# A change to a kernel

A Trainium2 kernel in Tile for eight cores. Each change is traced through the code before it is run; then its result is given, and at the end why.

## The reference

~~~python
import numpy as np
import jax
import jax.numpy as jnp
def _softmax(x, axis=-1):
    return jax.nn.softmax(x, axis=axis)
def _gelu(x):
    return jax.nn.gelu(x, approximate=True)
def _silu(x):
    return jax.nn.silu(x)
def _sigmoid(x):
    return jax.nn.sigmoid(x)
def _layernorm(x, axis=-1, eps=1e-05):
    m = jnp.mean(x, axis=axis, keepdims=True)
    v = jnp.var(x, axis=axis, keepdims=True)
    return (x - m) / jnp.sqrt(v + eps)
def _scatter_add(tgt, idx, src, axis=0):
    return tgt.at[idx].add(src)
def _segment_sum(src, seg, n):
    return jax.ops.segment_sum(src, seg, n)
kernel_name = 'mk_rec_standalone_d1_rec_r8_3d0e9f'
def setup_float32(seed: int=0):
    np.random.seed(seed)
    _w = jnp.asarray
    def _rec_inputs():
        import jax
        import jax.numpy as jnp
        _rk = jax.random.key(0)
        r_inputs = -0.000520686 + 1.00062 * jax.random.normal(jax.random.fold_in(_rk, 1), (512, 256), jnp.float32)
        return r_inputs
    r_inputs = _rec_inputs()
    def _L0_rec_setup():
        import jax, jax.numpy as jnp
        import numpy as np
        NUM_FIELDS = 32
        EMBED_DIM = 64
        CIN_UNITS = [128, 128, 128]
        BATCH = 1024
        key = jax.random.key(0)
        ks = jax.random.split(key, 9)
        inputs = jax.random.normal(ks[0], (BATCH, NUM_FIELDS * EMBED_DIM), dtype=jnp.float32)
        W1 = jax.random.normal(ks[1], (CIN_UNITS[0], NUM_FIELDS * NUM_FIELDS), dtype=jnp.float32) * 0.02
        b1 = jax.random.normal(ks[2], (CIN_UNITS[0],), dtype=jnp.float32) * 0.02
        W2 = jax.random.normal(ks[3], (CIN_UNITS[1], NUM_FIELDS * CIN_UNITS[0]), dtype=jnp.float32) * 0.02
        b2 = jax.random.normal(ks[4], (CIN_UNITS[1],), dtype=jnp.float32) * 0.02
        W3 = jax.random.normal(ks[5], (CIN_UNITS[2], NUM_FIELDS * CIN_UNITS[1]), dtype=jnp.float32) * 0.02
        b3 = jax.random.normal(ks[6], (CIN_UNITS[2],), dtype=jnp.float32) * 0.02
        fc_W = jax.random.normal(ks[7], (1, sum(CIN_UNITS)), dtype=jnp.float32) * 0.02
        fc_b = jax.random.normal(ks[8], (1,), dtype=jnp.float32) * 0.02
        return {'inputs': inputs, 'W1': W1, 'b1': b1, 'W2': W2, 'b2': b2, 'W3': W3, 'b3': b3, 'fc_W': fc_W, 'fc_b': fc_b}
    _L0_rec_all = _L0_rec_setup()
    _L0_rec_in = {k: v for k, v in _L0_rec_all.items() if k in ('W1', 'b1', 'W2', 'b2', 'W3', 'b3', 'fc_W', 'fc_b')}
    del _L0_rec_all
    return {'r_inputs': r_inputs, 'L0_rec_W1': _L0_rec_in['W1'], 'L0_rec_b1': _L0_rec_in['b1'], 'L0_rec_W2': _L0_rec_in['W2'], 'L0_rec_b2': _L0_rec_in['b2'], 'L0_rec_W3': _L0_rec_in['W3'], 'L0_rec_b3': _L0_rec_in['b3'], 'L0_rec_fc_W': _L0_rec_in['fc_W'], 'L0_rec_fc_b': _L0_rec_in['fc_b']}
def reference_float32(r_inputs, L0_rec_W1, L0_rec_b1, L0_rec_W2, L0_rec_b2, L0_rec_W3, L0_rec_b3, L0_rec_fc_W, L0_rec_fc_b):
    import jax
    import jax.numpy as jnp
    def _L0_rec_ref(inputs, W1, b1, W2, b2, W3, b3, fc_W, fc_b):
        import jax, jax.numpy as jnp
        import numpy as np
        NUM_FIELDS = 32
        EMBED_DIM = 64
        CIN_UNITS = [128, 128, 128]
        BATCH = 1024
        X0 = inputs.reshape(-1, NUM_FIELDS, EMBED_DIM)
        Xi = X0
        pools = []
        for W, b in ((W1, b1), (W2, b2), (W3, b3)):
            out_ch = W.shape[0]
            m = Xi.shape[1]
            Wr = W.reshape(out_ch, NUM_FIELDS, m)
            Xi = jnp.einsum('bhd,bmd,ohm->bod', X0, Xi, Wr) + b[None, :, None]
            pools.append(Xi.sum(axis=-1))
        concat = jnp.concatenate(pools, axis=-1)
        return concat @ fc_W.T + fc_b
    y = _L0_rec_ref(r_inputs, L0_rec_W1, L0_rec_b1, L0_rec_W2, L0_rec_b2, L0_rec_W3, L0_rec_b3, L0_rec_fc_W, L0_rec_fc_b)
    return y
_drawn_inputs = setup_float32
def setup_float32(seed=0):
    import zlib
    import numpy as np
    out = dict(_drawn_inputs(seed))
    spreads = {}
    factors = {}
    for name, (base, spread) in spreads.items():
        noise = np.random.default_rng([zlib.crc32(name.encode()), seed]).standard_normal(out[name].shape)
        drawn = base * np.exp(spread * noise) if base else spread * noise
        out[name] = jnp.asarray(drawn.astype(out[name].dtype))
    for name, factor in factors.items():
        out[name] = (out[name] * factor).astype(out[name].dtype)
    return out
def setup_inputs():
    return {k: jnp.asarray(v).astype(jnp.bfloat16) for k, v in setup_float32(0).items()}
def reference(**inputs):
    out = reference_float32(**{k: v.astype(jnp.float32) for k, v in inputs.items()})
    return jax.tree.map(lambda v: v.astype(jnp.bfloat16), out)
~~~

## The kernel

This version passes the check below.

~~~python
import struct
from concourse import bass, mybir
from concourse.ap import AP
BF = mybir.dt.bfloat16
F32 = mybir.dt.float32
ALU = mybir.AluOpType
ACTF = mybir.ActivationFunctionType
ENG = mybir.EngineType
GROUPS = [list(range(8))]
ONE_PAIR = struct.unpack("f", struct.pack("I", 0x3F803F80))[0]
def input_shard_spec():
    m = ("core_a", "core_b", "hbm")
    return {
        "r_inputs": (m, None),
        "L0_rec_W1": (m, None),
        "L0_rec_b1": (m,),
        "L0_rec_W2": (None, m),
        "L0_rec_W3": (None, m),
    }
def window(view, start, dims):
    return AP(view.tensor, view.offset + start, [list(view.ap[0])] + [list(d) for d in dims])
def kernel(tc, ins, outs):
    nc = tc.nc
    x, w1, w2, w3 = (ins[k] for k in ("r_inputs", "L0_rec_W1", "L0_rec_W2", "L0_rec_W3"))
    fcw, fcb = ins["L0_rec_fc_W"], ins["L0_rec_fc_b"]
    b1, b2, b3 = ins["L0_rec_b1"], ins["L0_rec_b2"], ins["L0_rec_b3"]
    with (
        tc.sbuf_pool(name="sb", bufs=1) as sb,
        tc.psum_pool(name="psA", bufs=5) as psA,
        tc.psum_pool(name="ps", bufs=1) as ps,
        nc.allow_non_contiguous_dma(reason="small vectors"),
        tc.manual_schedule(engines={ENG.PE, ENG.DVE, ENG.Activation, ENG.SP, ENG.Pool}),
    ):
        w3s = sb.tile([128, 4, 128], BF, name="w3s")
        w2s = sb.tile([128, 4, 128], BF, name="w2s")
        w1z = sb.tile([16, 3072], BF, name="w1z")
        XD = sb.tile([128, 512], BF, name="XD")
        X0e = sb.tile([128, 512], BF, name="X0e")
        B = sb.tile([128, 512], BF, name="B")
        ones = sb.tile([128, 128], BF, name="ones")
        idh = sb.tile([128, 2, 32], BF, name="idh")
        idw = sb.tile([128, 2, 128], BF, name="idw")
        P = sb.tile([128, 4, 32, 4], BF, name="P")
        E = sb.tile([128, 5, 32, 4], BF, name="E")
        ws = sb.tile([128, 5, 32, 4], BF, name="ws")
        wd = sb.tile([128, 128], BF, name="wd")
        fc3 = sb.tile([128, 1], BF, name="fc3")
        b2c = sb.tile([128, 1], BF, name="b2c")
        b3c = sb.tile([128, 1], BF, name="b3c")
        LB = sb.tile([128, 129], BF, name="LB")
        dm = sb.tile([128, 512], BF, name="dm")
        x1 = sb.tile([128, 4, 129], F32, name="x1")
        sel = sb.tile([128, 2], F32, name="sel")
        v3m = sb.tile([128, 2, 4], BF, name="v3m")
        v3r = sb.tile([128, 4, 4, 4, 2], BF, name="v3r")
        v3d = sb.tile([128, 4], BF, name="v3d")
        v3t = sb.tile([128, 97], BF, name="v3t")
        zx = sb.tile([128, 65], BF, name="zx")
        w1m = sb.tile([128, 5, 16], BF, name="w1m")
        w1t = sb.tile([128, 8, 5, 16], BF, name="w1t")
        cm = sb.tile([128, 128], BF, name="cm")
        clm = sb.tile([128, 2, 128], BF, name="clm")
        Cf = sb.tile([128, 4, 128], BF, name="Cf")
        Cb = sb.tile([128, 4, 128], BF, name="Cb")
        cs = [sb.tile([128, 2, 128], BF, name=f"cs{k}") for k in range(2)]
        fcbb = sb.tile([2, 1], BF, name="fcbb")
        ym = sb.tile([2, 4], BF, name="ym")
        ya = sb.tile([2, 8, 4], BF, name="ya")
        ysum = sb.tile([128, 4], F32, name="ysum")
        seen = sb.tile([1, 1], F32, name="seen")
        junk = sb.tile([128, 4, 129], BF, name="junk")
        pid = nc.vector.partition_id()
        xv = x.rearrange("(b h4) (hh d) -> (h4 hh) b d", b=8, hh=4)
        nc.gpsimd.dma_start(out=fc3[:], in_=fcw[:, 256:384].rearrange("a p -> p a"))
        nc.sync.dma_start(out=w3s[:].rearrange("p a b -> p (a b)"), in_=w3[:, :])
        nc.sync.dma_start(out=w1z[:].rearrange("m (u k) -> m u k", u=3),
                          in_=w1[:, :].unsqueeze(1).to_broadcast([16, 3, 1024]))
        nc.sync.dma_start(out=X0e[0:32, :].rearrange("p (b d) -> p b d", b=8), in_=xv)
        nc.vector.memset(ones[:].bitcast(F32), ONE_PAIR)
        nc.vector.memset(wd[:], 0.0)
        nc.vector.memset(dm[:, 0:128], 0.0)
        nc.gpsimd.memset(ws[:].rearrange("m t h q -> m (t h q)").bitcast(F32), 0.0)
        nc.gpsimd.affine_select(out=idh[:], in_=ones[:, 0:64].rearrange("p (u j) -> p u j", u=2),
                                pattern=[[0, 2], [-1, 32]], compare_op=ALU.is_equal,
                                fill=0.0, base=0, channel_multiplier=1)
        nc.vector.memset(dm[:, 128:512], 0.0)
        nc.scalar.activation(junk[0:1, 0, 0:1], dm[0:1, 0:1], ACTF.Copy)
        nc.sync.dma_start(out=wd[0:16, 64:65], in_=b1.rearrange("(p a) -> p a", a=1))
        nc.sync.dma_start(out=w2s[:].rearrange("p a b -> p (a b)"), in_=w2[:, :])
        nc.sync.dma_start(out=XD[0:32, :].rearrange("p (b d) -> p b d", b=8), in_=xv)
        nc.sync.dma_start(out=v3t[:, 96:97], in_=fcw[:, 128:256].rearrange("a p -> p a"))
        idf = idh[:].rearrange("p u j -> p (u j)")
        nc.vector.memset(X0e[64:128, :].bitcast(F32), ONE_PAIR)
        nc.vector.tensor_copy(E[:, 4], window(idf, 0, [[1, 32], [0, 4]]))
        nc.vector.tensor_copy(E[:, 0:4], window(idf, 1, [[4, 4], [1, 32], [1, 4]]))
        nc.scalar.activation(X0e[32:64, :].rearrange("p (a b) -> p a b", a=4),
                             ones[32:64].unsqueeze(1).to_broadcast([32, 4, 128]), ACTF.Copy)
        nc.vector.tensor_scalar(E[:, 3, :, 3:4], E[:, 3, :, 3:4], 0.5, None, ALU.mult)
        nc.vector.memset(XD[64:128, :].bitcast(F32), ONE_PAIR)
        nc.sync.dma_start(out=b2c[:], in_=b2.rearrange("(p a) -> p a", a=1))
        nc.sync.dma_start(out=b3c[:], in_=b3.rearrange("(p a) -> p a", a=1))
        x1ps = ps.tile([128, 4, 128], F32, name="x1ps")
        x1all = x1ps[:].rearrange("p a b -> p (a b)")
        misc = ps.tile([128, 320], F32, name="misc")
        cps = ps.tile([128, 512], F32, name="cps")
        def keep_busy(n):
            for _ in range(n):
                nc.tensor.matmul(x1ps[:, 0], dm[:, 0:128], dm[:, 0:128], start=False, stop=False)
        with tc.collective(replica_groups=GROUPS, sems=6,
                           shared_outs=[v3t[:, 0:64], w1t[:], Cf[:], Cb[:], LB[0:64, 0:128], ya[:]]) as cc:
            sv, sw, sc, sd, sl, sy = cc.sems
            wide = idw[:].rearrange("p u j -> p (u j)")
            nc.gpsimd.affine_select(out=idw[:], in_=ones[:].unsqueeze(1).to_broadcast([128, 2, 128]),
                                    pattern=[[0, 2], [-1, 128]], compare_op=ALU.is_equal,
                                    fill=0.0, base=0, channel_multiplier=1)
            XX = [sb.tile([128, 512], BF, name=f"xx{t}") for t in range(4)]
            def pick(k, cols=slice(0, 512)):
                A = psA.tile([128, cols.stop - cols.start], F32, name="A")
                nc.tensor.matmul(A[:], E[:, k].rearrange("p h q -> p (h q)"), X0e[:, cols], start=True, stop=True)
                return A
            for _ in range(2):
                nc.tensor.matmul(x1ps[:, 0], dm[:, 0:128], dm[:, 0:128], start=True, stop=True)
            for k in range(2):
                nc.tensor.matmul(x1all, dm[:, 0:128], dm[:], start=True, stop=k < 1)
            keep_busy(1)
            def rows(r):
                return w1z[:, 32 * r:32 * r + 512].rearrange("m (a b) -> m a b", b=32)[:, :, 0:16]
            nc.gpsimd.tensor_copy(wd[0:16, 32:64], window(w1z[:], 2048, [[33, 32]]))
            nc.vector.tensor_copy(rows(17), rows(48))
            wst = ws[0:16].rearrange("m t h q -> m t q h")
            nc.vector.tensor_add(wst[:, 0:3], window(w1z[:], 1, [[4, 3], [1, 4], [33, 32]]),
                                 window(w1z[:], 1056, [[128, 3], [32, 4], [33, 32]]))
            nc.scalar.activation(wst[:, 4], window(w1z[:], 1440, [[32, 4], [33, 32]]), ACTF.Copy)
            nc.vector.tensor_copy(P[:], window(wide, 7, [[16, 4], [4, 32], [3, 4]]))
            nc.vector.memset(v3t[:, 64:96], 0.0)
            nc.vector.memset(zx[:, 0:64], 0.0)
            nc.vector.memset(LB[64:128, :], 0.0)
            nc.vector.memset(LB[0:64, 128:129], 0.0)
            nc.sync.dma_start(out=LB[64:65, 0:128], in_=fcw[0:1, 0:128])
            nc.sync.dma_start(out=fcbb[:], in_=fcb.rearrange("(p a) -> p a", a=1).to_broadcast([2, 1]))
            for i in range(4):
                nc.tensor.matmul(misc[:, i:i + 1], w3s[:, i, :], fc3[:], start=True, stop=True)
            nc.scalar.activation(v3m[:], misc[:, 0:4].unsqueeze(1).to_broadcast([128, 2, 4]), ACTF.Copy)
            nc.scalar.activation(wst[:, 3], window(w1z[:], 13, [[1, 4], [33, 32]]), ACTF.Copy)
            iv = cc.remote_dma_broadcast_einops(v3t[:, 0:64].rearrange("p (u r f) -> p u r f", u=2, r=8), v3m[:],
                                                remote_sem=sv, repeat="R p u f -> S p u R f")
            cc.wait_inc(sv, iv, acquire=[v3t[:, 0:64]])
            nc.gpsimd.tensor_mul(XD[32:64, :], X0e[0:32, :], X0e[0:32, :])
            lo, hi = slice(0, 256), slice(256, 512)
            keep_busy(1)
            nc.tensor.matmul(x1ps[:, 0, 0:40], dm[:, 0:128], dm[:, 0:40], start=False, stop=False)
            B0, B1 = pick(4, lo), pick(4, hi)
            nc.scalar.activation(B[:, 0:256], B0[:], ACTF.Copy)
            A0 = psA.tile([128, 512], F32, name="A")
            def pick_a0(c):
                nc.tensor.matmul(A0[:, c], E[:, 0].rearrange("p h q -> p (h q)"), X0e[:, c], start=True, stop=True)
            pick_a0(slice(0, 192))
            Wp = psA.tile([128, 5, 16], F32, name="A")
            I16 = idh[:, 0, 0:16]
            wsf = ws[:].rearrange("m t h q -> m t (h q)")
            for t in range(3):
                nc.tensor.matmul(Wp[:, t], wsf[:, t], I16, start=True, stop=True)
            for t in (4, 3):
                nc.tensor.matmul(Wp[:, 3], wsf[:, t], I16, start=t == 4, stop=t == 3)
            nc.tensor.matmul(Wp[:, 4], wd[:], I16, start=True, stop=True)
            nc.scalar.activation(w1m[:], Wp[:], ACTF.Copy)
            pick_a0(slice(192, 512))
            nc.scalar.activation(B[:, 256:512], B1[:], ACTF.Copy)
            nc.scalar.activation(zx[:, 64:65], fc3[:], ACTF.Copy)
            iw = cc.remote_dma_broadcast_einops(w1t[:].rearrange("p r t m -> p r (t m)"),
                                                w1m[:].rearrange("p t m -> p (t m)"),
                                                remote_sem=sw, repeat="R p f -> S p R f")
            cc.wait_inc(sw, iw, acquire=[w1t[:]])
            v = v3t[:, bass.ds(pid * 4 + 1, 34)]
            nc.vector.tensor_copy(v3r[:], window(v, 0, [[1, 4], [1, 4], [4, 4], [15, 2]]))
            nc.vector.tensor_copy(v3d[:], v3t[:, bass.ds(pid * 4, 4)])
            for c in (lo, hi):
                nc.vector.tensor_mul(XX[0][:, c], A0[:, c], B[:, c])
            A1l = cps[:, hi]
            nc.tensor.matmul(A1l, E[:, 1].rearrange("p h q -> p (h q)"), X0e[:, lo], start=True, stop=True)
            for i in range(4):
                nc.tensor.matmul(cps[32 * i:32 * i + 32, 0:128], v3r[:, i].rearrange("p q t w -> p (q t w)"), w2s[:, i, :],
                                 start=True, stop=True, tile_position=(0, 32 * i))
            for i in range(4):
                nc.tensor.matmul(misc[32 * i:32 * i + 32, 192:320], v3d[:, i:i + 1].to_broadcast([128, 32]),
                                 w2s[:, i, :], start=True, stop=True, tile_position=(0, 32 * i))
            for i in range(4):
                nc.tensor.matmul(misc[32 * i:32 * i + 32, 64:192], v3t[:, 96:97].to_broadcast([128, 32]), w2s[:, i, :],
                                 start=True, stop=True, tile_position=(0, 32 * i))
            A1h = psA.tile([128, 2, 128], F32, name="A")
            for k in range(2):
                nc.tensor.matmul(A1h[:, k], E[:, 1].rearrange("p h q -> p (h q)"), X0e[:, 256 + 128 * k:384 + 128 * k],
                                 start=True, stop=True)
            A2l, A2h = pick(2, lo), pick(2, hi)
            A3l, A3h = pick(3, lo), pick(3, hi)
            nc.scalar.activation(cm[:], cps[:, 0:128], ACTF.Copy)
            for sem, X, w in ((sd, Cb, 1), (sc, Cf, 0)):
                ic = cc.remote_dma_broadcast_einops(
                    X[:], cm[w:128:2], remote_sem=sem, repeat="R (p t) m -> S (R p) t m", sizes={"t": 4})
                cc.wait_inc(sem, ic, acquire=[X[:]])
            nc.scalar.activation(clm[:].rearrange("p x m -> p (x m)"), misc[:, 64:320], ACTF.Copy)
            il = cc.remote_dma_broadcast_einops(LB[0:64, 0:128], clm[0:128:32], remote_sem=sl,
                                                repeat="R h x m -> S (x R h) m")
            cc.wait_inc(sl, il, acquire=[LB[0:64, 0:128]])
            a1 = sb.tile([128, 256], BF, name="a1")
            nc.scalar.activation(a1[:], A1h[:].rearrange("p a b -> p (a b)"), ACTF.Copy)
            nc.vector.tensor_mul(XX[1][:, lo], A1l, B[:, lo])
            nc.gpsimd.tensor_mul(XX[1][:, hi], a1[:], B[:, hi])
            a23 = sb.tile([128, 2, 256], BF, name="a23")
            nc.scalar.activation(a23[:, 0], A2h[:], ACTF.Copy)
            nc.scalar.activation(a23[:, 1], A3h[:], ACTF.Copy)
            nc.vector.tensor_mul(XX[2][:, lo], A2l[:], B[:, lo])
            nc.vector.tensor_mul(XX[3][:, lo], A3l[:], B[:, lo])
            for t in (2, 3):
                nc.vector.tensor_mul(XX[t][:, hi], a23[:, t - 2], B[:, hi])
            blk = [slice(128 * k, 128 * k + 128) for k in range(4)]
            def x1_add(t, ks=range(4), last=False):
                for k in ks:
                    nc.tensor.matmul(x1ps[:, k].rearrange("p (r m) -> p r m", r=8), (XX[t] if t < 4 else XD)[:, blk[k]],
                                     w1t[:, :, t], start=False, stop=last and k == 3)
            x1_add(4)
            nc.tensor.matmul(misc[0:65, 8:9], v3t[:, 32:97], b2c[:], start=True, stop=False)
            nc.tensor.matmul(misc[0:65, 8:9], zx[:], b3c[:], start=False, stop=True)
            nc.scalar.activation(LB[0:65, 128:129], misc[0:65, 8:9], ACTF.Copy)
            x1_add(0)
            x1_add(1, range(2))
            x1_add(2, range(1))
            cs012 = psA.tile([128, 3, 128], F32, name="A")
            csp = [cs012[:, t] for t in range(3)] + [cps[:, 0:128]]
            for t in range(4):
                nc.tensor.matmul(csp[t], P[:, t].rearrange("p h q -> p (h q)"), Cb[:, 3 - t], start=True, stop=t < 3)
            x1_add(2, range(1, 2))
            x1_add(3, range(2))
            nc.tensor.matmul(csp[3], idw[:, 0], Cf[:, 3], start=False, stop=True)
            for t in (2, 1):
                x1_add(t, range(2, 4))
            x1_add(3, range(2, 4), last=True)
            nc.vector.tensor_add(cs[0][:], cs012[:, 0:2], Cf[:, 0:2])
            nc.vector.tensor_add(cs[1][:, 0], csp[2], Cf[:, 2])
            nc.scalar.activation(cs[1][:, 1], csp[3], ACTF.Copy)
            for c in (slice(0, 1), slice(1, 4)):
                nc.scalar.activation(x1[:, c, 0:128], x1ps[:, c], ACTF.Copy)
            nc.vector.memset(x1[:, :, 128:129], 1.0)
            nc.vector.memset(sel[:], 0.0)
            nc.vector.memset(sel[0:64, 0:1], 1.0)
            nc.vector.memset(sel[64:128, 1:2], 1.0)
            nc.vector.tensor_copy(seen[:], x1[0:1, 0, 0:1])
            dps = [psA.tile([128, 129], F32, name="A") for _ in range(4)]
            def d_add(k, t, first=False, last=False):
                if t == 4:
                    nc.tensor.matmul(dps[k][:], XD[:, blk[k]], LB[:, 0:129], start=first, stop=last)
                else:
                    nc.tensor.matmul(dps[k][:, 0:128], XX[t][:, blk[k]], cs[t // 2][:, t % 2], start=first, stop=last)
            for k in range(4):
                d_add(k, 4, first=True)
            for k in range(2):
                d_add(k, 0)
            for k in range(4):
                for t in range(k < 2, 4):
                    d_add(k, t, last=t == 3)
                nc.vector.scalar_tensor_tensor(junk[:, k], dps[k][:], 1.0, x1[:, k], ALU.mult, ALU.mult,
                                               accum_out=ysum[:, k:k + 1])
            nc.tensor.matmul(misc[0:2, 32:36], idh[0:2, 0, 0:2], fcbb[:].to_broadcast([2, 4]), start=True, stop=False)
            nc.tensor.matmul(misc[0:2, 32:36], sel[:], ysum[:], start=False, stop=True)
            nc.vector.tensor_copy(ym[:], misc[0:2, 32:36])
            iy = cc.remote_dma_broadcast_einops(ya[:], ym[:], remote_sem=sy, repeat="R p f -> S p R f")
            cc.wait_inc(sy, iy, acquire=[ya[:]])
        nc.sync.dma_start(out=outs[0].rearrange("(r k i) a -> i (r k a)", r=8, k=4),
                          in_=ya[:].rearrange("p r k -> p (r k)"))
~~~

## The check

Each version is built for the chip and then run in the instruction-level simulator with its race detector on. The run must end, and the outputs must be finite and agree with the reference within bounds. A version can fail by a data race, a semaphore race, a deadlock, NaN or inf, wrong values, a read of memory that it has not written, or a refusal by the build. The simulator fills memory that was never written with NaN and refuses most reads of bytes that still belong to an earlier tile. Tile gives a tile its slot at its first write; tiles of one tag take their slots in the order in which the code first writes them, while other ready work may be reordered; a deadlock over slots is found when the kernel is built.

## Change 1, to the kernel above

~~~diff
--- before.py
+++ after.py
@@ -53,13 +53,13 @@
         sel = sb.tile([128, 2], F32, name="sel")
         v3m = sb.tile([128, 2, 4], BF, name="v3m")
         v3r = sb.tile([128, 4, 4, 4, 2], BF, name="v3r")
-        v3d = sb.tile([128, 4], BF, name="v3d")
+        vv = sb.tile([128, 4, 32], BF, name="vv")
         v3t = sb.tile([128, 97], BF, name="v3t")
         zx = sb.tile([128, 65], BF, name="zx")
         w1m = sb.tile([128, 5, 16], BF, name="w1m")
         w1t = sb.tile([128, 8, 5, 16], BF, name="w1t")
         cm = sb.tile([128, 128], BF, name="cm")
-        clm = sb.tile([128, 2, 128], BF, name="clm")
+        clm = sb.tile([128, 128], BF, name="clm")
         Cf = sb.tile([128, 4, 128], BF, name="Cf")
         Cb = sb.tile([128, 4, 128], BF, name="Cb")
         cs = [sb.tile([128, 2, 128], BF, name=f"cs{k}") for k in range(2)]
@@ -87,8 +87,8 @@
         nc.scalar.activation(junk[0:1, 0, 0:1], dm[0:1, 0:1], ACTF.Copy)
         nc.sync.dma_start(out=wd[0:16, 64:65], in_=b1.rearrange("(p a) -> p a", a=1))
         nc.sync.dma_start(out=w2s[:].rearrange("p a b -> p (a b)"), in_=w2[:, :])
+        nc.sync.dma_start(out=v3t[:, 96:97], in_=fcw[:, 128:256].rearrange("a p -> p a"))
         nc.sync.dma_start(out=XD[0:32, :].rearrange("p (b d) -> p b d", b=8), in_=xv)
-        nc.sync.dma_start(out=v3t[:, 96:97], in_=fcw[:, 128:256].rearrange("a p -> p a"))
         idf = idh[:].rearrange("p u j -> p (u j)")
         nc.vector.memset(X0e[64:128, :].bitcast(F32), ONE_PAIR)
         nc.vector.tensor_copy(E[:, 4], window(idf, 0, [[1, 32], [0, 4]]))
@@ -101,7 +101,7 @@
         nc.sync.dma_start(out=b3c[:], in_=b3.rearrange("(p a) -> p a", a=1))
         x1ps = ps.tile([128, 4, 128], F32, name="x1ps")
         x1all = x1ps[:].rearrange("p a b -> p (a b)")
-        misc = ps.tile([128, 320], F32, name="misc")
+        misc = ps.tile([128, 192], F32, name="misc")
         cps = ps.tile([128, 512], F32, name="cps")
         def keep_busy(n):
             for _ in range(n):
@@ -133,7 +133,7 @@
             nc.scalar.activation(wst[:, 4], window(w1z[:], 1440, [[32, 4], [33, 32]]), ACTF.Copy)
             nc.vector.tensor_copy(P[:], window(wide, 7, [[16, 4], [4, 32], [3, 4]]))
             nc.vector.memset(v3t[:, 64:96], 0.0)
-            nc.vector.memset(zx[:, 0:64], 0.0)
+            nc.vector.memset(vv[:].rearrange("p i c -> p (i c)").bitcast(F32), 0.0)
             nc.vector.memset(LB[64:128, :], 0.0)
             nc.vector.memset(LB[0:64, 128:129], 0.0)
             nc.sync.dma_start(out=LB[64:65, 0:128], in_=fcw[0:1, 0:128])
@@ -167,13 +167,15 @@
             pick_a0(slice(192, 512))
             nc.scalar.activation(B[:, 256:512], B1[:], ACTF.Copy)
             nc.scalar.activation(zx[:, 64:65], fc3[:], ACTF.Copy)
+            nc.scalar.activation(zx[:, 0:64], dm[:, 0:64], ACTF.Copy)
             iw = cc.remote_dma_broadcast_einops(w1t[:].rearrange("p r t m -> p r (t m)"),
                                                 w1m[:].rearrange("p t m -> p (t m)"),
                                                 remote_sem=sw, repeat="R p f -> S p R f")
             cc.wait_inc(sw, iw, acquire=[w1t[:]])
             v = v3t[:, bass.ds(pid * 4 + 1, 34)]
             nc.vector.tensor_copy(v3r[:], window(v, 0, [[1, 4], [1, 4], [4, 4], [15, 2]]))
-            nc.vector.tensor_copy(v3d[:], v3t[:, bass.ds(pid * 4, 4)])
+            nc.vector.tensor_copy(vv[:, :, 16], v3t[:, bass.ds(pid * 4, 4)])
+            nc.vector.tensor_copy(vv[:, :, 0], v3t[:, 96:97].to_broadcast([128, 4]))
             for c in (lo, hi):
                 nc.vector.tensor_mul(XX[0][:, c], A0[:, c], B[:, c])
             A1l = cps[:, hi]
@@ -182,25 +184,25 @@
                 nc.tensor.matmul(cps[32 * i:32 * i + 32, 0:128], v3r[:, i].rearrange("p q t w -> p (q t w)"), w2s[:, i, :],
                                  start=True, stop=True, tile_position=(0, 32 * i))
             for i in range(4):
-                nc.tensor.matmul(misc[32 * i:32 * i + 32, 192:320], v3d[:, i:i + 1].to_broadcast([128, 32]),
-                                 w2s[:, i, :], start=True, stop=True, tile_position=(0, 32 * i))
-            for i in range(4):
-                nc.tensor.matmul(misc[32 * i:32 * i + 32, 64:192], v3t[:, 96:97].to_broadcast([128, 32]), w2s[:, i, :],
+                nc.tensor.matmul(misc[32 * i:32 * i + 32, 64:192], vv[:, i], w2s[:, i, :],
                                  start=True, stop=True, tile_position=(0, 32 * i))
             A1h = psA.tile([128, 2, 128], F32, name="A")
             for k in range(2):
                 nc.tensor.matmul(A1h[:, k], E[:, 1].rearrange("p h q -> p (h q)"), X0e[:, 256 + 128 * k:384 + 128 * k],
                                  start=True, stop=True)
-            A2l, A2h = pick(2, lo), pick(2, hi)
+            A2l = psA.tile([128, 256], F32, name="A")
+            for c in (slice(0, 64), slice(64, 256)):
+                nc.tensor.matmul(A2l[:, c], E[:, 2].rearrange("p h q -> p (h q)"), X0e[:, c], start=True, stop=True)
+            A2h = pick(2, hi)
             A3l, A3h = pick(3, lo), pick(3, hi)
             nc.scalar.activation(cm[:], cps[:, 0:128], ACTF.Copy)
             for sem, X, w in ((sd, Cb, 1), (sc, Cf, 0)):
                 ic = cc.remote_dma_broadcast_einops(
                     X[:], cm[w:128:2], remote_sem=sem, repeat="R (p t) m -> S (R p) t m", sizes={"t": 4})
                 cc.wait_inc(sem, ic, acquire=[X[:]])
-            nc.scalar.activation(clm[:].rearrange("p x m -> p (x m)"), misc[:, 64:320], ACTF.Copy)
-            il = cc.remote_dma_broadcast_einops(LB[0:64, 0:128], clm[0:128:32], remote_sem=sl,
-                                                repeat="R h x m -> S (x R h) m")
+            nc.scalar.activation(clm[:], misc[:, 64:192], ACTF.Copy)
+            il = cc.remote_dma_broadcast_einops(LB[0:64, 0:128], clm[0:128:16], remote_sem=sl,
+                                                repeat="R (h x) m -> S (x R h) m", sizes={"x": 2})
             cc.wait_inc(sl, il, acquire=[LB[0:64, 0:128]])
             a1 = sb.tile([128, 256], BF, name="a1")
             nc.scalar.activation(a1[:], A1h[:].rearrange("p a b -> p (a b)"), ACTF.Copy)
~~~

### Trace

1. Hunks, in the diff's order.
 - `v3d` [128,4] is replaced by `vv` [128,4,32] BF, which is 256 B per partition against 8.
 - `clm` shrinks from [128,2,128] to [128,128].
 - The `v3t[:, 96:97]` load moves ahead of the `XD[0:32]` load on the SP queue.
 - `misc` shrinks from 320 to 192 F32 columns, in one PSUM bank.
 - The DVE memset of `zx[:, 0:64]` becomes a memset of `vv`, and `zx[:, 0:64]` is now written on ScalarE from `dm[:, 0:64]`.
 - The `v3d` copy becomes two copies, into `vv[:, :, 16]` and `vv[:, :, 0]`.
 - Eight matmuls into `misc[…, 64:192]` and `misc[…, 192:320]` become four into `misc[…, 64:192]`.
 - `A2l` is made by hand, in column pieces 0:64 and 64:256, tag `A`.
 - `clm` is copied from `misc[:, 64:192]`, and the `sl` broadcast takes `clm[0:128:16]` with "R (h x) m -> S (x R h) m".

2. Names and space. `v3d` was written once and read once; both lines are gone, so no use remains. The SBUF change is +224 B for `vv` (the 8 B of `v3d` were padded to 32) and -256 B for `clm`: slightly smaller. `misc` occupies one bank before and after. Its remaining uses are columns 0:4, 8:9, 32:36 and 64:192, so the largest end is exactly 192 and nothing runs out of bounds.

3. `vv` initialisation. `vv[:].rearrange("p i c -> p (i c)").bitcast(F32)` is 128 BF elements, 64 words, and contiguous, so the zero memset covers all 256 B. Are the later strided copies ordered after it? Both are DVE writes to the same tile, later in program order, and Tile tracks the write-after-write. Columns 0 and 16 of each group of 32 are then replaced, and the other 30 remain written zeros. No NaN reaches the PE through `vv[:, i]`.

4. Sources of the two copies. `v3t[:, bass.ds(pid * 4, 4)]` is [128,4], as is `vv[:, :, 16]`; for pid 0 it reads columns 0:4 and for pid 7 columns 28:32, inside the u=0 half of the received block. The wait is still `cc.wait_inc(sv, iv, acquire=[v3t[:, 0:64]])`, earlier in the code. The second copy reads `v3t[:, 96:97].to_broadcast([128, 4])`, written by the SP load. The reader moves from PE to DVE, and a DMA-to-DVE dependency is one that Tile tracks. Moving the load earlier removes no wait: its target has no earlier accessor, and `v3t[:, 64:96]` is a different column range.

5. Could the DVE now stall in a cycle? DVE order is `v3r`, `vv` 16, `vv` 0, then the `XX[0]` products. Besides earlier DVE work, the new copy waits only for the SP load, which depends on nothing from inside the collective. PE waits for `vv` after the `cps` matmuls, which already need `v3r`. The peers' sends of `v3m` and `w1m` come before this in each core's code and do not wait for `vv`. There is no cycle.

6. Matmul shapes. For i=0 the stationary `vv[:, 0]` is [128 K, 32 M], the moving `w2s[:, 0, :]` is [128,128], and the output is `misc[0:32, 64:192]` at `tile_position=(0, 0)`. For i=2 the output is partitions 64:96 at (0, 64); for i=3 it is 96:128 at (0, 96). The output start partition equals the column tile each time. Each uses start=True in its own quadrant; the Trainium skill's PSUM page says a first matmul clears bits over the bank and the quadrants it writes, so they do not disturb each other. Does the clear damage a live group elsewhere in `misc`? Columns 0:4 were finished and read into `v3m`; columns 8:9 and 32:36 open later. No group is open.

7. Values of the rows. Row 32i+0 holds `v3t[:, 96]` times `w2s[:, i]`, formerly x=0 (`64:192`, first half of `clm`). Row 32i+16 holds `v3t[:, pid*4+i]` times `w2s[:, i]`, formerly x=1 (`192:320`). Column `vv[:, i, 16]` takes element i of the slice, matching the former `v3d[:, i:i + 1]`. The values are unchanged.

8. `clm` and the send. The activation reads [128,128] from `misc[:, 64:192]`, all of it written by the four matmuls. `clm[0:128:16]` is partitions 0, 16, 32, 48, 64, 80, 96, 112. Under "(h x)" with x=2, partition index 2h+x is row 32h+16x: x=0, h=0 is row 0; x=1, h=1 is row 48; x=1, h=3 is row 112. Destination "(x R h)" is 32x+4R+h: for rank 5, h=1, x=1 this is 32+20+1=53, as before. 2·8·4=64 rows fill `LB[0:64, 0:128]`.

9. Does the two-level partition pattern mis-address? The Trainium skill's DMA page warns that a non-leading SBUF dim stepping partitions builds and runs wrongly. Here the source partitions are split into h and x, and the destination partitions into x and h. The old line already split the destination partitions into x and h, and the `Cf`/`Cb` sends split source partitions as "(p t)", so this helper must break such patterns into legal transfers in both directions separately. Having both in one send is new, and how the helper lowers it is not printed. The amount waited for, `il`, is its own return value, so a different number of transfers is counted consistently. This remains a residual risk, not a shown fault.

10. `zx`. ScalarE writes column 64 from `fc3`, then 0:64 from `dm[:, 0:64]`, which `memset(dm[:, 0:128], 0.0)` filled. Together they cover all 65 columns, and the reader `zx[:]` in the `misc[0:65, 8:9]` matmul comes later. ScalarE Copy with BF in and out in SBUF is legal. The values are zeros as before.

11. `A2l`. It is first written after `A1h` and before `A2h`, as before, so the order in which tiles take the five `A` slots is unchanged. The first piece writes columns 0:64 and the second 64:256, both with start=True. The second clears the first's bits but not its data, and nothing accumulates later. All 256 columns are written before `tensor_mul(XX[2][:, lo], A2l[:], …)`.

12. Weighing. Rows, zeros, shapes, banks and waits all carry over. The riskiest new access is the `sl` send from `clm[0:128:16]`; its index map is closed by `repeat="R (h x) m -> S (x R h) m", sizes={"x": 2}`, and the wait by `cc.wait_inc(sl, il, …)`. A refusal of that doubly split pattern, or its mis-addressing, is the remaining possibility. The forecast is a pass.

Verdict before the run: it passes the check (chance of passing: 85 in 100).

### Result

The version passed the check.

## Why change 1 passed

A near version gave wrong values:

~~~text
AssertionError: relative error 1.490221e+00 > 2e-2
assert 1.4902207776845198 < 0.02
~~~

From that version to this one:

~~~diff
--- before.py
+++ after.py
@@ -175,6 +175,6 @@
             v = v3t[:, bass.ds(pid * 4 + 1, 34)]
             nc.vector.tensor_copy(v3r[:], window(v, 0, [[1, 4], [1, 4], [4, 4], [15, 2]]))
-            nc.vector.tensor_copy(vv[:, :, 0], v3t[:, bass.ds(pid * 4, 4)])
-            nc.vector.tensor_copy(vv[:, :, 16], v3t[:, 96:97].to_broadcast([128, 4]))
+            nc.vector.tensor_copy(vv[:, :, 16], v3t[:, bass.ds(pid * 4, 4)])
+            nc.vector.tensor_copy(vv[:, :, 0], v3t[:, 96:97].to_broadcast([128, 4]))
             for c in (lo, hi):
                 nc.vector.tensor_mul(XX[0][:, c], A0[:, c], B[:, c])
~~~

The easiest thing to break was which of the two vectors ends in which half of `LB`. The merged matmul turns column c of `vv[:, i]` into row 32i+c of `misc[…, 64:192]`. `clm[0:128:16]` under "R (h x) m -> S (x R h) m" then sends row 32h to `LB` row 4R+h and row 32h+16 to row 32+4R+h.

The `LB` rows meet `XD` as contraction partitions. `XD[0:32]` holds x and `XD[32:64]` its square. In the kernel before the change, x=0 was `misc[…, 64:192]`, made from `v3t[:, 96:97]`, and x=1 was columns 192:320, made from `v3d`. So the fc column must sit at 0 and the `pid * 4` slice at 16, as `nc.vector.tensor_copy(vv[:, :, 16], v3t[:, bass.ds(pid * 4, 4)])` and its partner have it.

The near version put the slice in `vv[:, :, 0]` and the fc column in `vv[:, :, 16]`. Every shape, wait and write stays legal, but the linear coefficients multiply the squares and the reverse. The result is finite, with relative error 1.490221e+00 against 2e-2. The rule comes from the code's index map.

The trace in hindsight. The forecast was right. Steps 7 and 8 decided it: row 32i+0 carries the fc column, row 32i+16 the `pid * 4` slice, and row 48 of rank 5 goes to 32+20+1=53, which recounts correctly. Neither step says that `XD[0:32]` and `XD[32:64]` hold x and its square, which is why the order matters. Step 9 rested on a guess about unprinted lowering ("this helper must break such patterns into legal transfers"); the pass settles that doubt for the simulator only, since no run on a chip is shown.

To carry over. When two matmuls are merged by packing their stationary vectors into columns of one tile, follow each column through output row, strided send and destination row to the operand it finally multiplies, because a swap there stays legal and finite.
